# A change to a kernel

A Trainium2 kernel in raw Bass. Each change is traced through the code before it is run; then its result is given, and at the end why.

## The inputs

From the reference program:

~~~python
kernel_name = 'mk_xattn_seq_d4_seqx_r4_f4b385'
~~~

The reference program's inputs, by name, type and shape:

~~~text
x: float32 [8, 112, 256]
ctx_768: float32 [8, 375, 192]
mask_BxS_bf0: bool [8, 112]
mask_BxS2_bf0: bool [8, 375]
L0_xattn_Wq1: float32 [256, 1024]
L0_xattn_Wk1: float32 [256, 1024]
L0_xattn_Wv1: float32 [256, 1024]
L0_xattn_Wo1: float32 [1024, 256]
L0_xattn_bo1: float32 [256]
L0_xattn_Wq2: float32 [256, 1024]
L0_xattn_Wk2: float32 [192, 1024]
L0_xattn_Wv2: float32 [192, 1024]
L0_xattn_Wo2: float32 [1024, 256]
L0_xattn_bo2: float32 [256]
L0_xattn_Wp: float32 [256, 2048]
L0_xattn_bp: float32 [2048]
L0_xattn_Wf: float32 [1024, 256]
L0_xattn_bf: float32 [256]
L0_xattn_g1: float32 [256]
L0_xattn_b1: float32 [256]
L0_xattn_g2: float32 [256]
L0_xattn_b2: float32 [256]
L0_xattn_g3: float32 [256]
L0_xattn_b3: float32 [256]
L1_xattn_wq1: float32 [256, 1024]
L1_xattn_wk1: float32 [256, 1024]
L1_xattn_wv1: float32 [256, 1024]
L1_xattn_wo1: float32 [1024, 256]
L1_xattn_bo1: float32 [256]
L1_xattn_wq2: float32 [256, 1024]
L1_xattn_wk2: float32 [192, 1024]
L1_xattn_wv2: float32 [192, 1024]
L1_xattn_wo2: float32 [1024, 256]
L1_xattn_bo2: float32 [256]
L1_xattn_w_ff1: float32 [256, 2048]
L1_xattn_b_ff1: float32 [2048]
L1_xattn_w_ff2: float32 [1024, 256]
L1_xattn_b_ff2: float32 [256]
L1_xattn_ln1_g: float32 [256]
L1_xattn_ln1_b: float32 [256]
L1_xattn_ln2_g: float32 [256]
L1_xattn_ln2_b: float32 [256]
L1_xattn_ln3_g: float32 [256]
L1_xattn_ln3_b: float32 [256]
L2_xattn_Wq: float32 [256, 1024]
L2_xattn_Wk: float32 [192, 1024]
L2_xattn_Wv: float32 [192, 1024]
L2_xattn_Wo: float32 [1024, 256]
L2_xattn_bo: float32 [256]
L2_xattn_gamma: float32 [256]
L2_xattn_beta: float32 [256]
L3_xattn_ln1_w: float32 [256]
L3_xattn_ln1_b: float32 [256]
L3_xattn_qkv_w: float32 [256, 768]
L3_xattn_qkv_b: float32 [768]
L3_xattn_proj_w: float32 [256, 256]
L3_xattn_proj_b: float32 [256]
L3_xattn_ln2_w: float32 [256]
L3_xattn_ln2_b: float32 [256]
L3_xattn_q_w: float32 [256, 256]
L3_xattn_q_b: float32 [256]
L3_xattn_k_w: float32 [192, 256]
L3_xattn_k_b: float32 [256]
L3_xattn_v_w: float32 [192, 256]
L3_xattn_v_b: float32 [256]
L3_xattn_out_w: float32 [256, 256]
L3_xattn_out_b: float32 [256]
L3_xattn_ln3_w: float32 [256]
L3_xattn_ln3_b: float32 [256]
L3_xattn_mlp1_w: float32 [256, 1024]
L3_xattn_mlp1_b: float32 [1024]
L3_xattn_mlp2_w: float32 [1024, 256]
L3_xattn_mlp2_b: float32 [256]
~~~

## The kernel

This version passes the check below. Parts that the changes do not touch are left out, as marked.

~~~python
from collections import namedtuple
from contextlib import ExitStack
from itertools import zip_longest
import numpy as np
import concourse.bass as bass
from concourse import mybir
B, T, C = 8, 112, 256
S2, E = 375, 192
SP = S2 + 1
KM = S2 // 3
H = 16
PAIR = 2 * T
NPAIR = B // 2
CHUNK = 4 * T
# ... lines 15 to 18 left out
def make_stages():
    W = 1024
    L0s = dict(i=0, self_=True, small=False, ln=0, res=0, q=(0, 0, W), k=(1, 0, W), v=(2, 0, W), o=(3, 0, C),
               qscale=0.125, escale=1.0, nscale=1.0)
    L0c = dict(i=1, self_=False, small=False, ln=1, res=1, q=(4, 0, W), k=(5, 0, W), v=(0, 0, W), o=(1, 0, C),
               qscale=0.125, escale=1.0, nscale=1.0)
    L1s = dict(i=2, self_=True, small=False, ln=3, res=3, q=(5, 0, W), k=(0, 0, W), v=(1, 0, W), o=(2, 0, C),
               qscale=0.125, escale=1.0, nscale=1.0)
    L1c = dict(i=3, self_=False, small=False, ln=4, res=4, q=(3, 0, W), k=(4, 0, W), v=(5, 0, W), o=(0, 0, C),
# ... lines 28 to 36 stand in the diff
FFS = {1: FF(2, 3, 4, 2, 2, 0, "erf"), 3: FF(1, 2, 3, 5, 5, 16, "tanh"), 6: FF(None, 0, 1, 9, 9, 32, "erf")}
GELUS = {1: ((0, 1, 2), (3, 4, 5), (6, 7)), 3: ((0, 1, 2), (3, 4, 5), (6, 7)), 6: ((0, 1, 2, 3, 4, 5), (6, 7))}
GELU_AFTER = {1: ((1, 0), (2, 1), (3, 3)), 3: ((1, 0), (2, 1), (3, 3)), 6: ((2, 1), (3, 2))}
POOL_HID = {1: (0, 1, 2, 3, 4, 5), 3: (0, 1, 2, 3, 4, 5), 6: (0, 1, 2, 6)}
# ... lines 41 to 53 stand in the diff
Ev = namedtuple("Ev", "kind s b i m", defaults=(0, 0, 0, 0))
PIECES = ("q", "qk", "k", "v", "ta", "tb", "wo", "ff2", "lnt", "ffg", "ffa")
class Shape:
    def __init__(self, st):
        self.G = 4 if st.self_ else 1
        self.NU = H // self.G
        self.GS = 2 if st.self_ and not st.small else 4
# ... lines 61 to 66 stand in the diff
        self.krows = T if st.self_ else KM
        self.VH = H * self.M // 512
        self.NO = 1 if st.small else 2
        self.per = self.NS // self.NO
    def heads(self, u):
        if self.G == 1:
            return [(u // self.HPT, u % self.HPT)]
        if self.HPT == 2:
            return [(4 * (u // 2) + j, u % 2) for j in range(4)]
        return [(j, u) for j in range(4)]
    def units(self, i):
        return range(self.GS * i, self.GS * (i + 1))
    def beside(self, i):
# ... lines 80 to 86 stand in the diff
NCROSS = {(s, b): B * n + b for n, s in enumerate(CROSS) for b in range(B)}
UNITS = [(s, b, u) for s in range(7) for b in range(B) for u in range(SHAPES[s].NU)]
# ... lines 89 to 118 left out
def chunks_of(e):
    s, t = e.s, e.i
    if e.kind in ("lnt", "ta", "tb"):
        return []
    if e.kind in ("ffg", "ffa"):
        item = FF_ITEMS[s][1 if e.kind == "ffg" else 0]
        return [(item, t // 4), (item, 2 + t // 4)]
    if e.kind == "ff2":
# ... lines 127 to 133 stand in the diff
def split(s, b):
    return s in (1, 3, 4) and b > 1
def joined(s, b):
    return s in (1, 3, 4) and 0 < b < B
def values_joined(s, b, o):
    return s in (1, 3, 4) and 0 < b < B - o
def beside_ring(e):
    return e.kind == "v" and e.m == 1 and values_joined(e.s, e.b, e.i)
# ... lines 142 to 144 left out
def fill(s, b, i):
    st, sh = STAGES[s], SHAPES[s]
    pr, odd, last = b // 2, b % 2, b == B - 1
    out = []
    if st.self_ and not st.small:
# ... lines 150 to 166 left out
        if i == 0 and b >= 2:
            out.append(Ev("lnt", st.ln + 1, b - 2))
# ... lines 169 to 181 stand in the diff
            out.append(Ev("tb", s, b - 2))
        if b == 2:
# ... lines 184 to 189 left out
    if not st.small:
# ... lines 191 to 202 left out
        if i in (1, 2):
            out += [Ev("v", s, b, 1, m) for m in (() if i == 1 and values_joined(s, b, 1) else (0, 1) if i == 1 else (2,))]
        if last and s in FFS:
# ... lines 206 to 212 stand in the diff
            elif opened:
                out.append(Ev("wo", s - 1, B - 1))
# ... lines 215 to 227 left out
    if b == 0 and i == 0:
        out += [Ev("v", s, 0, 0, 2), Ev("wo", 5, B - 3), Ev("ta", 5, B - 2), Ev("lnt", st.ln, B - 4), Ev("tb", 5, B - 2)]
# ... lines 230 to 241 stand in the diff
        if i == 1:
            out.append(Ev("lnt", st.ln + 1, b - 2))
# ... lines 244 to 266 left out
    order = [Ev("lnt", 0, 0), Ev("lnt", 0, 1)] + [Ev("qk", 0, 0, t) for t in range(5)]
    scored, held = [], []
# ... lines 269 to 297 left out
        scored = [Ev("trans", d.s, d.b, u) for u in SHAPES[d.s].units(d.i)]
# ... lines 299 to 337 left out
    if e.kind in ("q", "ql", "k") and e.s < 6 and split(e.s, e.b if e.kind == "k" else 2 * e.b) and (engine == "pool" or e.kind == "ql"):
        return LATER
    return AHEAD.get(e.kind, 0.)
def duration(engine, e):
    k = e.kind
    st = STAGES[e.s] if k in ("set", "trans", "av", "v", "wo", "scores", "norm", "ao") else None
    if engine == "sp":
# ... lines 345 to 357 stand in the diff
    if engine == "act":
# ... lines 359 to 372 left out
        return dict(tb=.74, qk=.76, w=.6, q=.35, ffg=.62, ctx=.9, lnt=.45, k=.5)[k]
    if engine == "dve":
# ... lines 375 to 379 left out
            return .7
# ... lines 381 to 387 stand in the diff
    return [e for e in pieces if e.kind in ("k", "v") and (e.s, e.b) == (s, b)]
def plan():
    pe = tensor_order()
    pieces = [e for e in pe if e.kind in PIECES]
    item_pieces = {}
    for e in pieces:
        for item, _ in chunks_of(e):
# ... lines 395 to 405 left out
    after, late, ready_at = {}, {}, {}
    def task(engine, e, *needs, late_by=None, not_before=0.):
        after[engine, e] = [n for n in needs if n is not None]
        late[engine, e] = LATE[engine] if late_by is None else late_by
        ready_at[engine, e] = not_before
    def made(e):
        return "pe", joints.get(e, e)
    def evicted(e):
        if e.kind == "q" and e.s == 6:
            return "dve", e._replace(kind="ql")
        if e.kind in ("q", "v") or by_act(e):
            return "act", e
        if e.kind == "ffg" and e.b == 0:
            return "dve", e._replace(kind="raw")
        if e.kind in ("ffg", "trans") or e.kind == "qk" and (e.s == 5 and e.b or (e.s, e.b, e.i % 2) == (0, 0, 0)):
            return "act", e
        return "dve", e
# ... lines 423 to 443 left out
    for n, e in enumerate(pe):
        s, b = e.s, e.b
        needs = []
# ... lines 447 to 450 left out
        if e.kind in PIECES:
            needs += [("dve", Ev("w", i, 0, c, CHUNKS.index((i, c)))) for i, c in chunks_of(e)]
        if e.kind in ("q", "qk"):
            needs += [turned_norm(STAGES[s].ln, 2 * b + j) for j in range(2)]
        elif e.kind in ("k", "v"):
# ... lines 456 to 466 left out
        elif e.kind in ("ffg", "ffa"):
            needs += [turned_norm(FFS[s].ln, 4 * b + j) for j in range(4)]
        elif e.kind == "ff2":
            needs += splits(s, b // 4)
# ... lines 471 to 476 stand in the diff
                    needs += [("dve", Ev("ql", s, b // 2, t)) if s == 6 or split(s, b) else ("act", Ev("q", s, b // 2, t)), ("pool", Ev("k", s, b, t)) if s == 6 or split(s, b) else evicted(Ev("k", s, b, t))]
            needs += [read(unit_no(s, b, u) - 4) for u in us if unit_no(s, b, u) > 3]
# ... lines 479 to 489 left out
        task("pe", e, *needs)
        if e.kind in ("q", "v"):
# ... lines 492 to 502 stand in the diff
            r = FFS[s].res if e.kind == "ff2" else STAGES[s].res
            task("pool", Ev("xb", r, b), ("dve", Ev("hn", r, b)), ("sp", Ev("bo", r)) if r > 1 else ("sp", Ev("x", 1)),
# ... lines 505 to 520 left out
        elif e.kind in ("ffg", "ffa"):
# ... lines 522 to 555 left out
        elif e.kind == "trans":
            V = there_before(unit_no(s, b, e.i), turned_place)
# ... lines 558 to 574 left out
        needs = [(engine, Ev("ctx", 0, b - 1)) for engine in ("dve", "pool")] if b else [("dve", Ev("w", 3, 0, 3, N_FIRST - 1))]
# ... lines 576 to 584 left out
        before = [i for i in range(item) if SLOT_OF[i] == SLOT_OF[item]]
# ... lines 586 to 593 left out
        for r, kind in [(STAGES[s].res, "wo")] + ([(FFS[s].res, "ff2")] if s in FFS else []):
# ... lines 595 to 606 left out
    for key, needs in after.items():
# ... lines 608 to 611 left out
    order = {engine: [] for engine in LATE}
# ... lines 613 to 617 left out
    for _ in range(len(after)):
# ... lines 619 to 628 left out
        start, _, n, engine, e, ready = best
# ... lines 630 to 647 left out
def number(events, *kinds):
    return {e: n + 1 for n, e in enumerate(e for e in events if e.kind in kinds)}
def program(nc, x_in, ctxT, wts, lnp, bo, bff, bsm, lo_rows, mask_s, mask_x, out):
    F32, F32R, I32, U8 = mybir.dt.float32, mybir.dt.float32r, mybir.dt.int32, mybir.dt.uint8
    ACT, ALU, AX = mybir.ActivationFunctionType, mybir.AluOpType, mybir.AxisListType
    order, stats, norms = plan()
    assert stats == [(e.s, e.b) for e in order["pool"] if e.kind == "rstd"]
    piece_no = number(order["pe"], *PIECES)
    av_no = number(order["pe"], "av")
    work_no = number([e for e in order["pe"] if not beside_ring(e)], "trans", *PIECES)
    work_at = {n: e for e, n in work_no.items()}
# ... lines 659 to 664 stand in the diff
    qk5_no = number([e for e in order["act"] if e.s == 5], "qk")
    x_no = number(order["dve"], "wo", "ff2")
# ... lines 667 to 680 left out
        if e.kind in PIECES:
# ... lines 682 to 690 left out
    for engine, kind in (("act", "scores"), ("dve", "scores"), ("pool", "norm"), ("act", "trans")):
        units = [unit_no(e.s, e.b, e.i) for e in order[engine] if e.kind == kind]
        assert units == list(range(BASE[5] if kind == "norm" else BASE[6] + B * H))
    with ExitStack() as ctx:
        def sb(name, shape, dt=F32):
            return ctx.enter_context(nc.sbuf_tensor(name, shape, dt))
        def sem(name):
            return ctx.enter_context(nc.semaphore(name))
# ... lines 699 to 701 left out
        W = sb("W", [128, 6, 2, 2048], F32R)
# ... lines 703 to 707 left out
        KF = sb("KF", [128, 8, SP])
        q_place = nc.sbuf_base
        QF = sb("QF", [128, 8, PAIR])
        KF_hi = nc.alloc_sbuf_tensor_at("KF_hi", [128, 8, SP], F32R, offset=k_place)
        QF_hi = nc.alloc_sbuf_tensor_at("QF_hi", [128, 8, PAIR], F32R, offset=q_place)
        V = sb("V", [128, 3, 1024])
        place = nc.sbuf_base
        hid_hi_t, hid_lo_t = sb("hid_hi_t", [128, 8, CHUNK], F32R), sb("hid_lo_t", [128, 8, CHUNK], F32R)
        hid_hi_f = nc.alloc_sbuf_tensor_at("hid_hi_f", [128, 8 * CHUNK], F32, offset=place)
        hid_lo_f = nc.alloc_sbuf_tensor_at("hid_lo_f", [128, 8 * CHUNK], F32, offset=place + 4 * 8 * CHUNK)
        rest = nc.alloc_sbuf_tensor_at("rest", [128, 16 * CHUNK], F32R, offset=place)
        whole_f = nc.alloc_sbuf_tensor_at("whole_f", [128, 16 * CHUNK], F32, offset=place)
# ... lines 720 to 726 stand in the diff
        maskf = sb("maskf", [T, 2, SP])
        src_half = nc.alloc_sbuf_tensor_at("src_half", [128, 2, SP], F32R, offset=place)
# ... lines 729 to 734 left out
        lo_rows_sb = sb("lo_rows_sb", [128, 1])
# ... lines 736 to 744 left out
        ve, rstd, mhalf = sb("ve", [T, 4]), sb("rstd", [T, 4]), sb("mhalf", [T, 1])
        early_exp = sb("early_exp", [1, 1])
        ctx_split = nc.dram_tensor("ctx_split", [B, 128, 3 * SP], F32).ap()
        def bank(name):
            return ctx.enter_context(nc.psum_tensor(name, [128, 512], F32))
        pS = [bank("pS%d" % i) for i in range(4)]
        pO = bank("pO")
        pG = [bank("pG%d" % i) for i in range(3)]
        consts_in = sem("consts_in")
# ... lines 754 to 767 left out
        pieces = sem("pieces")
        scored = sem("scored")
# ... lines 770 to 776 left out
        attended = sem("attended")
        ao_hi, ao_lo = sem("ao_hi"), sem("ao_lo")
        ones_set, bias_in = sem("ones_set"), sem("bias_in")
        ao_out, ao_inv, ao_normed = sem("ao_out"), sem("ao_inv"), sem("ao_normed")
# ... lines 781 to 787 stand in the diff
        gelu_ready, hid_ready = sem("gelu_ready"), sem("hid_ready")
# ... lines 789 to 799 left out
        def wait(eng, s, n):
            key = (id(eng), id(s))
            if n > waited.get(key, 0):
                waited[key] = n
                eng.wait_ge(s, n)
# ... lines 805 to 819 left out
        def scored_after(s, b, i):
            return unit_no(s, b, 2 * i + 1) + 1
        def q_tile(s, b, t):
            return t + 4 * (b // 2 % 2) if STAGES[s].small else t
        def k_tile(s, b, t):
            if not STAGES[s].small:
                return t
            return t + 4 * ((b // 2 if STAGES[s].self_ else b) % 2)
# ... lines 828 to 836 stand in the diff
                return 0
# ... lines 838 to 844 stand in the diff
        def values_free(e):
# ... lines 846 to 867 left out
        def rest_free(eng, s):
            if s == 1:
                wait(eng, ctx_out, 16 * B)
            else:
                wait(eng, pieces, piece_no[Ev("ff2", 1 if s == 3 else 3, B - 1)])
        def hid_free(eng, s, t):
            if s < 6:
                rest_free(eng, s)
# ... lines 876 to 889 stand in the diff
            view = KF[0:T, a // SP, :] if buf == "KF" else (P if buf == "P" else hid_lo_f)[0:T, a:a + n]
            return view, 0 if V is None else V + 1
        def turned(U):
            buf, a, n = turned_place(U)
            V = there_before(U, turned_place)
# ... lines 895 to 899 left out
        def bank_read(eng, U):
            if U >= BASE[5]:
                wait(eng, maxed, U + 1)
            elif U >= 0:
                wait(eng, exped, U + 1)
# ... lines 905 to 908 left out
        def heads_of(view, part):
            return view.rearrange("p (h d) -> p h d", d=32)[:, :, 16 * part:16 * part + 16]
# ... lines 911 to 914 left out
        def w_view(slot, hl, col, n):
            return W[:, slot, hl, col:col + n]
# ... lines 917 to 983 left out
        def _(pe):
            def mm(o, l, r, first, last):
                return nc.tensor.matmul(o, l, r, start=first, stop=last)
            def accumulate(o, passes):
                for i, (l, r) in enumerate(passes):
                    ins = mm(o, l, r, i == 0, i == len(passes) - 1)
                return ins
# ... lines 991 to 1032 left out
            for e in order["pe"]:
# ... lines 1034 to 1066 left out
                elif e.kind == "kk":
                    n = NCROSS[s, b]
                    slot, col, ks = st.k
                    for t in range(2):
# ... lines 1071 to 1073 left out
                        ins = mm(g_bank(Ev("k", s, b, e.i + t))[:, 0:SP], lo, c, False, True)
                    if e.m:
# ... lines 1076 to 1078 left out
                        slot, col, ks = st.v
                        for m in range(2):
                            rows = slice(64 * m, 64 * m + 64)
                            c = src_half[rows, n % 2, KM:2 * KM] if m else src[rows, n % 2, 2 * SP:2 * SP + KM]
                            ins = mm(g_bank(f._replace(m=m))[0:KM, :], c, w_view(slot, 1, col + ks + o * 512, 512)[rows], False, True)
                    ins.then_inc(pieces, 4 if e.m else 2)
                elif e.kind in ("v", "vp"):
# ... lines 1086 to 1088 left out
                    if e.kind == "vp":
                        wait(pe, ao_lo, ao_no[Ev("ao", s, b - 1, e.i)])
# ... lines 1091 to 1097 stand in the diff
                        passes = []
                        for k in range(2):
                            ah, al = hT_hi[:, k, tok], hT_lo[:, k, tok]
                            passes += [(ah, wv[k][0]), (ah, wv[k][1]), (al, wv[k][0])]
                    else:
# ... lines 1103 to 1105 left out
                        passes = [(c[0], wv[0][0]), (c[0], wv[0][1]), (c[1], wv[0][0]), (c[2], wv[1][0]), (c[2], wv[1][1])]
                    if not st.self_ and values_joined(s, b, e.i) and e.m < 2:
# ... lines 1108 to 1114 stand in the diff
                    n = T if st.self_ else SP
# ... lines 1116 to 1121 stand in the diff
                                wait(pe, qk0_ready, qk0_no[Ev("qk", 0, 0, t)])
                            elif st.self_:
                                wait(pe, k_ready, k_no[Ev("qk", s, b // 2, t)])
                            else:
                                if st.small or split(s, b):
                                    wait(pe, ql_ready, ql_no[Ev("ql", s, b // 2, t)])
                                else:
                                    wait(pe, q_ready, q_no[Ev("q", s, b // 2, t)])
                                if st.small or split(s, b):
                                    wait(pe, k_split, split_no[Ev("k", s, b, t)])
                                elif Ev("k", s, b, t) in ka_no:
                                    wait(pe, ka_ready, ka_no[Ev("k", s, b, t)])
                                else:
                                    wait(pe, k_ready, k_no[Ev("k", s, b, t)])
                        bank_read(pe, unit(e, us[-1]) - 4)
                        if split(s, b):
                            for p in range(3):
                                for u in us:
                                    t, r = sh.heads(u)[0]
                                    rg = slice(rows * r, rows * (r + 1))
                                    q = queries_rest(t)[rg, qc] if p == 2 else QF_hi[rg, t, qc]
                                    k = keys_rest(t)[rg, :] if p == 1 else KF_hi[rg, t, :]
                                    ins = mm(pS[u % 4][0:T, 0:SP], q, k, p == 0, p == 2)
# ... lines 1145 to 1159 stand in the diff
                    if st.small:
                        wait(pe, exped, U + 1)
                    else:
                        pe.wait_ge(normed, U + 1)
                    for i in range(sh.G * sh.KT):
                        lhsT = probs(U)[0][:, i * sh.krows:(i + 1) * sh.krows]
                        ins = nc.tensor.transpose(g[0:sh.krows, i * T:(i + 1) * T], lhsT, ident[0:T, 0:T])
                    ins.then_inc(transposed, 1)
# ... lines 1168 to 1245 left out
        def _(act):
# ... lines 1247 to 1252 left out
            for e in order["act"]:
# ... lines 1254 to 1258 left out
                if e.kind in PIECES and e.kind != "lnt":
                    act.wait_ge(pieces, piece_no[e])
                if e.kind == "w":
# ... lines 1262 to 1266 left out
                    if before:
                        wait(act, pieces, item_last[before[-1]])
                    cols = columns(n)
                    act.activation(W[:, SLOT_OF[item], 0, cols], view[:, 0:cols.stop - cols.start], ACT.Copy).then_inc(w_hi, 1)
                elif e.kind == "q":
                    wait(act, scored, queries_free(s, b, e.i))
                    if st.small:
# ... lines 1274 to 1280 stand in the diff
                            rest_free(act, s)
                            act.activation(QF_hi[:, e.i, :], g[:, 0:PAIR], ACT.Copy, scale=st.qscale)
# ... lines 1283 to 1285 left out
                        act.activation(o, g[:, 0:PAIR], ACT.Copy, scale=st.qscale).then_inc(q_ready, 1)
                elif e.kind == "qk" and s == 0:
                    act.activation(QF[:, e.i, :], g[:, 0:PAIR], ACT.Copy, scale=st.qscale)
                    act.activation(KF[:, e.i, 0:PAIR], g[:, PAIR:2 * PAIR], ACT.Copy).then_inc(qk0_ready, 1)
# ... lines 1290 to 1292 left out
                elif e.kind == "ctx":
                    act.wait_ge(craw_in, 16 * b + 16)
                    wait(act, ctx_out, 16 * b)
                    for i in range(2):
                        ins = act.activation(cst[:, 2 * i, :], craw[:, i, :], ACT.Copy)
                    ins.then_inc(ctx_hi, 1)
# ... lines 1299 to 1305 stand in the diff
                    wait(act, scored, keys_free(s, b, e.i))
                    if split(s, b):
                        rest_free(act, s)
                    o = keys_rest(e.i, whole_f) if split(s, b) else KF[:, e.i, 0:SP]
                    act.activation(o, g[:, 0:SP], ACT.Copy).then_inc(ka_ready, 1)
                elif e.kind == "v":
                    wait(act, attended, values_free(e))
                    if s == 1 and b == 0 and e.m == 2:
                        wait(act, ctx_lo, B)
                        wait(act, ctx_lo2, B)
# ... lines 1316 to 1322 stand in the diff
                    r = U % 8
# ... lines 1324 to 1326 left out
                    for i in range(sh.G):
                        n = sh.keys
                        o = probs(U)[0][:, i * n:(i + 1) * n]
                        if st.small:
                            ins = act.activation(o, o, ACT.Exp, bias=nmax[:, r, i:i + 1], scale=-1.0 if s == 6 else 1.0)
                        else:
                            ins = act.activation(o, pS[U % 4][0:T, i * n:(i + 1) * n], ACT.Exp, bias=nmax[:, r, i:i + 1],
                                                 accum_out=rsum[:, r, i:i + 1])
                    ins.then_inc(exped, 1)
                elif e.kind == "trans":
# ... lines 1337 to 1339 left out
                    wait(act, attended, n)
# ... lines 1341 to 1375 left out
        def _(dve):
# ... lines 1377 to 1388 left out
            for e in order["dve"]:
# ... lines 1390 to 1392 left out
                if e.kind in PIECES:
                    g = g_bank(e)
                    dve.wait_ge(pieces, piece_no[e])
                if e.kind == "w":
                    n = e.m
                    item = CHUNKS[n][0]
                    cols = columns(n)
                    dve.wait_ge(w_hi, n + 1)
                    dve.tensor_tensor(W[:, SLOT_OF[item], 1, cols], raw(n)[1][:, 0:cols.stop - cols.start], W[:, SLOT_OF[item], 0, cols].bitcast(F32),
                                      ALU.subtract).then_inc(w_lo, 1)
# ... lines 1403 to 1405 left out
                elif e.kind == "k":
                    if st.small:
                        if b < 2:
# ... lines 1409 to 1415 stand in the diff
                        rest_free(dve, s)
                        dve.tensor_copy(keys_rest(e.i, whole_f), g[:, 0:SP]).then_inc(k_ready, 1)
                    else:
                        wait(dve, scored, keys_free(s, b, e.i))
                        dve.tensor_copy(KF[:, k_tile(s, b, e.i), 0:SP], g[:, 0:SP]).then_inc(k_ready, 1)
                elif e.kind == "ql":
                    f = e._replace(kind="q")
                    dve.wait_ge(q_ready, q_no[f])
                    if not st.small:
# ... lines 1425 to 1436 stand in the diff
                        dve.tensor_scalar(KF[:, t, 0:PAIR], g[:, PAIR:2 * PAIR], bsm_sb[:, 1, e.i:e.i + 1], None, ALU.add).then_inc(k_ready, 1)
                        continue
                    dve.tensor_scalar(QF[:, t, :], g[:, 0:PAIR], st.qscale, None, ALU.mult)
                    dve.tensor_copy(KF[:, t, 0:PAIR], g[:, PAIR:2 * PAIR]).then_inc(k_ready, 1)
                elif e.kind == "scores":
                    U = unit(e)
                    r = U % 8
                    dve.wait_ge(scored, U + 1)
                    ps = pS[U % 4][0:T, 0:sh.G * sh.keys]
                    if not st.small:
                        if sh.G > 1:
                            ps = ps.rearrange("p (g n) -> p g n", g=sh.G)
                        dve.tensor_reduce(nmax[:, r, 0:sh.G], ps, AX.X, ALU.max, negate=True).then_inc(maxed, 1)
                    else:
                        m = mask_no(s, b)
                        wait(dve, mask_ready, m + 1)
                        if s == 5:
                            wait(dve, pieces, piece_no[Ev("ff2", 3, B - 1)])
# ... lines 1455 to 1557 left out
        def _(pool):
# ... lines 1559 to 1567 left out
            for e in order["pool"]:
# ... lines 1569 to 1586 left out
                elif e.kind == "ones":
                    wait(pool, attended, av_no[Ev("av", 4, B - 1, 2 * e.i + 1)])
                    cols = V[0:KM, :, 512 * e.i:512 * e.i + 512]
                    for i in range(3):
                        ins = pool.memset(heads_of(cols[:, i, :], 1), 1.0)
                    ins.then_inc(ones_set, 1)
                elif e.kind == "k":
# ... lines 1594 to 1596 left out
                    else:
                        pool.wait_ge(k_ready, k_no[e])
                    if s < 6:
                        t = e.i
                        pool.tensor_scalar(KF_hi[:, t, :], keys_rest(t, whole_f), 1.0, 1.0, ALU.mult, ALU.mult).then_inc(k_part, 1)
# ... lines 1602 to 1617 stand in the diff
                    if FFS[s].value is None:
                        wait(pool, gelu_ready, gelu_no[Ev("gelu", s, 0, gelu_group(s, e.i))])
                    else:
                        pool.wait_ge(hid_ready, ffa_no[e._replace(kind="ffa")])
                    hid_free(pool, s, e.i)
                    pool.tensor_scalar(hid_hi_t[:, e.i, :], hid, 1.0, 1.0, ALU.mult, ALU.mult).then_inc(hid2_hi, 1)
                    pool.wait_ge(hid2_hi, n)
                    pool.tensor_tensor(hid_lo_t[:, e.i, :], hid, hid_hi_t[:, e.i, :].bitcast(F32), ALU.subtract).then_inc(hid2_lo, 1)
                elif e.kind == "rstd":
                    n, r = stat_no[s, b], ring((s, b))
                    pool.wait_ge(ln_ve, n)
                    pool.tensor_tensor(rstd[:, r:r + 1], ve[:, r:r + 1], mhalf[:, :], ALU.pow).then_inc(ln_rstd, 1)
                elif e.kind == "lnt":
# ... lines 1631 to 1633 left out
                    pool.tensor_scalar(hT_hi[:, :, tok], full[:, :, :], 1.0, 1.0, ALU.mult, ALU.mult).then_inc(hT_hi_ready, 1)
                    pool.wait_ge(hT_hi_ready, n - 2)
                    pool.tensor_tensor(hT_lo[:, :, tok], full[:, :, :], hT_hi[:, :, tok].bitcast(F32), ALU.subtract).then_inc(hT_ready, 1)
# ... lines 1637 to 1639 left out
                elif e.kind == "mask":
# ... lines 1641 to 1643 left out
                    if m == 0:
                        wait(pool, pieces, piece_no[Ev("v", 4, B - 1, 0, 1)])
# ... lines 1646 to 1649 left out
                    pool.tensor_scalar(mf, mask_words[:, m % 2, :].bitcast(U8)[:, 0:keys], MASKED, 1.0, ALU.mult, ALU.mult).then_inc(mask_f, 1)
# ... lines 1651 to 1653 left out
                    else:
                        pool.tensor_scalar(mf, mf, 1.0, 1.0, ALU.mult, ALU.mult).then_inc(mask_ready, 1)
def pack_weights(g):
    def k256(w):
        return w.reshape(2, 128, 1024).transpose(1, 0, 2).reshape(128, 2048)
    def k192(w):
# ... lines 1660 to 1671 stand in the diff
    def tiles(w):
        return w.reshape(2, 128, w.shape[1]).transpose(1, 0, 2).reshape(128, 2 * w.shape[1])
    L0, L1, L2, L3 = ("L%d_xattn_" % i for i in range(4))
    qkv = g[L3 + "qkv_w"]
    items = [k256(g[L0 + "Wq1"]), k256(g[L0 + "Wk1"]), k256(g[L0 + "Wv1"]), o1024(g[L0 + "Wo1"]),
             k256(g[L0 + "Wq2"]), k192(g[L0 + "Wk2"]), k192(g[L0 + "Wv2"]), o1024(g[L0 + "Wo2"]),
             k256(g[L0 + "Wp"][:, :1024]), k256(g[L0 + "Wp"][:, 1024:]), o1024(g[L0 + "Wf"]),
             k256(g[L1 + "wq1"]), k256(g[L1 + "wk1"]), k256(g[L1 + "wv1"]), o1024(g[L1 + "wo1"]),
# ... lines 1680 to 1689 stand in the diff
    import concourse.bacc as bacc
    from concourse.bass_utils import run_bass_kernel_spmd
    g = {k: np.asarray(v) for k, v in inputs.items()}
    L0, L1, L2, L3 = ("L%d_xattn_" % i for i in range(4))
# ... lines 1694 to 1700 stand in the diff
        m = np.ascontiguousarray(m).view(np.uint8)
        return np.concatenate([m, np.zeros((B, -m.shape[1] % 4), np.uint8)], 1).view(np.int32)
# ... lines 1703 to 1727 left out
~~~

## The check

Each version is built for the chip and then run in the instruction-level simulator with its race detector on. The run must end, and the outputs must be finite and agree with the reference within bounds. A version can fail by a data race, a semaphore race, a deadlock, NaN or inf, wrong values, a read of memory that it has not written, or a refusal by the build. The simulator fills memory that was never written with NaN and refuses most reads of bytes that still belong to an earlier tile. The race detector takes semaphore waits and drains, with what follows from them, as order. Queue order serves between TensorE's matmuls and transposes, except in the row-tile case below; on another engine it does not order a compute instruction's write after an earlier compute instruction's read, whatever the distance. It also counts as data races, when nothing orders them, two engines on one PSUM bank and 32-partition quadrant, reads included; two matmuls from different row tiles of one tiling mode into one bank and quadrant; and two Pool instructions in which different Q7 cores both read or both write the same 16 partitions, the cores being counted from each operand's start partition. A wait on an engine's compute instruction covers its earlier compute instructions. Most reads of SBUF or PSUM bytes last written under another tensor's name are refused, padding included.

## Change 1, to the kernel above

~~~diff
--- before.py
+++ after.py
@@ -28,9 +28,9 @@
                qscale=0.125, escale=1.0, nscale=1.0)
     L2c = dict(i=4, self_=False, small=False, ln=6, res=6, q=(4, 0, W), k=(5, 0, W), v=(0, 0, W), o=(1, 0, C),
                qscale=1.0, escale=1.0, nscale=0.125)
-    L3s = dict(i=5, self_=True, small=True, ln=7, res=7, q=(2, 0, W), k=(2, 512, W), v=(3, 0, 512), o=(3, 1024, C),
-               qscale=0.125, escale=1.0, nscale=1.0)
-    L3c = dict(i=6, self_=False, small=True, ln=8, res=8, q=(4, 0, 512), k=(5, 0, 512), v=(5, 1024, 512), o=(4, 1024, C),
+    L3s = dict(i=5, self_=True, small=True, ln=7, res=7, q=(2, 0, 512), k=(2, 256, 512), v=(2, 1024, 256), o=(3, 1024, C),
+               qscale=0.25, escale=1.0, nscale=1.0)
+    L3c = dict(i=6, self_=False, small=True, ln=8, res=8, q=(4, 0, 256), k=(5, 0, 256), v=(5, 512, 256), o=(4, 1024, C),
                qscale=1.0, escale=-0.25, nscale=1.0)
     return [Stage(**s) for s in (L0s, L0c, L1s, L1c, L2c, L3s, L3c)]
 FF = namedtuple("FF", "value gate out ln res bias act")
@@ -41,13 +41,17 @@
 FF_AT = {s: n for n, s in enumerate(sorted(FFS))}
 ITEM_OF = {
     0: dict(q=0, k=1, v=2, o=3), 1: dict(q=4, k=5, v=6, o=7), 2: dict(q=11, k=12, v=13, o=14),
-    3: dict(q=15, k=16, v=17, o=18), 4: dict(q=22, k=23, v=24, o=25), 5: dict(q=26, k=26, v=27, o=27),
+    3: dict(q=15, k=16, v=17, o=18), 4: dict(q=22, k=23, v=24, o=25), 5: dict(q=26, k=26, v=26, o=27),
     6: dict(q=28, k=29, v=29, o=28),
 }
 FF_ITEMS = {1: (8, 9, 10), 3: (19, 20, 21), 6: (None, 30, 31)}
 SLOT_OF = [0, 1, 2, 3, 4, 5, 0, 1, 2, 3, 4, 5, 0, 1, 2, 3, 4, 5, 0, 1, 2, 3, 4, 5, 0, 1, 2, 3, 4, 5, 0, 1]
 CHUNKS = [(i, c) for cs in ((0, 2), (1, 3)) for i in (0, 1) for c in cs] + \
-         [(2, c) for c in (0, 2, 1, 3)] + [(3, c) for c in range(4)] + [(i, c) for i in range(4, 32) for c in (0, 2, 1, 3)]
+         [(2, c) for c in (0, 2, 1, 3)] + [(3, c) for c in range(4)] + [(i, c) for i in range(4, 26) for c in (0, 2, 1, 3)] + \
+         [(26, 0), (26, 1), (26, 2), (27, 2), (27, 3), (28, 0), (29, 0), (29, 1), (28, 2), (28, 3)] + \
+         [(i, c) for i in (30, 31) for c in (0, 2, 1, 3)]
+SMALL_CHUNKS = {5: dict(qk=((26, 0), (26, 1)), v=((26, 2),), wo=((27, 2), (27, 3))),
+                6: dict(q=((28, 0),), k=((29, 0),), v=((29, 1),), wo=((28, 2), (28, 3)))}
 N_FIRST = 16
 N_LN = 10
 CROSS = (1, 3, 4, 6)
@@ -61,6 +65,7 @@
         self.NS = self.NU // self.GS
         self.HPT = 4 if st.small else 2
         self.NT = H // self.HPT
+        self.PT = 2 if st.small else 1
         self.M = 32 if st.small else 64
         self.keys = T if st.self_ else S2
         self.KT = 1 if st.self_ else 3
@@ -80,7 +85,7 @@
         us = self.units(i)
         return [us[c:c + self.HPT] for c in range(0, self.GS, self.HPT)]
     def tiles(self, us):
-        return sorted({t for u in us for t, _ in self.heads(u)})
+        return sorted({t // self.PT for u in us for t, _ in self.heads(u)})
 STAGES = make_stages()
 SHAPES = [Shape(s) for s in STAGES]
 BASE = [sum(B * sh.NU for sh in SHAPES[:i]) for i in range(len(SHAPES))]
@@ -127,7 +132,9 @@
         return [(FF_ITEMS[s][2], c) for c in range(4)]
     it = ITEM_OF[s]
     items = {"q": (it["q"],), "qk": (it["q"], it["k"]), "k": (it["k"],), "v": (it["v"],), "wo": (it["o"],)}[e.kind]
-    if STAGES[s].small or e.kind == "wo":
+    if STAGES[s].small:
+        return list(SMALL_CHUNKS[s][e.kind])
+    if e.kind == "wo":
         return [(i, c) for i in items for c in range(4)]
     half = t if e.kind == "v" else t // 4
     return [(i, c) for i in items for c in (half, 2 + half)]
@@ -169,13 +176,13 @@
         return out
     if st.self_:
         if pr < NPAIR - 1:
-            out += [Ev("qk", s, pr + 1, 2 * odd + j) for j in range(2)]
+            out.append(Ev("qk", s, pr + 1, odd))
             if b == 0:
                 out.append(Ev("v", s, 1))
         elif not odd:
-            out += [Ev("k", 6, 0, 0), Ev("k", 6, 0, 1), Ev("q", 6, 0, 0), Ev("k", 6, 0, 2)]
+            out += [Ev("k", 6, 0, 0), Ev("q", 6, 0, 0)]
         else:
-            out += [Ev("k", 6, 0, 3), Ev("q", 6, 0, 1), Ev("v", 6, 0, 0, 0), Ev("q", 6, 0, 2), Ev("v", 6, 0, 0, 1), Ev("q", 6, 0, 3)]
+            out += [Ev("k", 6, 0, 1), Ev("q", 6, 0, 1), Ev("v", 6, 0, 0, 0), Ev("v", 6, 0, 0, 1)]
         if b > 1:
             out.append(Ev("v", s, b))
             out.insert(1, Ev("ta", s, b - 2))
@@ -206,7 +213,7 @@
             out += [Ev("ffg", s, 0, t) for t in ((0, 1, 2), (3,), (4, 5), (6, 7))[i]]
             out += [Ev("ffa", s, 0, t) for t in ((), (0, 1, 2), (), ())[i]]
         if last and s == 4:
-            out += [Ev("qk", 5, 0, t) for t in ((0,), (1, 2), (3,), ())[i]]
+            out += [Ev("qk", 5, 0, t) for t in ((0,), (1,), (), ())[i]]
         if i == 2:
             if b:
                 out.append(Ev("wo", s, b - 1))
@@ -230,12 +237,12 @@
     if b == 0 and i == 1:
         out += [Ev("lnt", st.ln, B - 3), Ev("wo", 5, B - 2)]
     if not last:
-        keys = ((0, 1), (2,), (3,), ()) if b else ((), (0,), (1,), (2, 3))
+        keys = ((0,), (1,), (), ()) if b else ((), (0,), (1,), ())
         out += [Ev("k", s, b + 1, t) for t in keys[i]]
         if i == 1 and b > 1:
             out.append(Ev("lnt", st.ln + 1, b - 2))
-        if pr < NPAIR - 1 and i in (0, 2):
-            out.append(Ev("q", s, pr + 1, 2 * odd + i // 2))
+        if pr < NPAIR - 1 and i == 0:
+            out.append(Ev("q", s, pr + 1, odd))
         if i:
             out.append(Ev("v", s, b + 1, 0, i - 1))
     else:
@@ -345,13 +352,13 @@
         return .06
     if engine == "pe":
         if k == "set":
-            return 1.25 if st.self_ else .7 if st.small else 1.2 if split(e.s, e.b) else 1.75
+            return 1.25 if st.self_ else .65 if st.small else 1.2 if split(e.s, e.b) else 1.75
         if k == "trans":
             return .48 if st.self_ else .37
         if k == "av":
             return .9 if st.self_ else .8 if st.small else 1.5
         if k == "v":
-            return .01 if beside_ring(e) else 1.42 if st.self_ else .94 if e.m == 0 and values_joined(e.s, e.b, e.i) else 1.17
+            return .01 if beside_ring(e) else (.72 if st.self_ else .6) if st.small else 1.42 if st.self_ else .94 if e.m == 0 and values_joined(e.s, e.b, e.i) else 1.17
         if k == "wo":
             return .75 if st.small else 2.83
         return dict(ta=.48, tb=.27, q=.68, qk=1.36, k=.69 if joined(e.s, e.b) else .86, kk=.5 if e.m else .26, vp=.94, lnt=.23, ffg=1.24, ffa=1.24, ff2=2.83)[k]
@@ -381,7 +388,7 @@
         return dict(ta=.75, tb=.68, hn=.42, ql=.65, w=.58, stat=.75, k=.55, qk=.72, norm=.15, wo=1.1, ff2=1.1, lnt=.78, ctx=.5, ffa=1.65, raw=.65, hid=1.1, lnr=.4)[k]
     if k == "norm":
         return 1.2 if st.self_ else .6
-    return dict(hid=1.8, lnt=1.15, k=1.65, ones=.8, rstd=.6, ctx=.9, bq=.2, xb=.7, mask=1.)[k]
+    return dict(qm=.5, hid=1.8, lnt=1.15, k=1.65, ones=.8, rstd=.6, ctx=.9, bq=.2, xb=.7, mask=1.)[k]
 def gelu_group(s, t):
     return [t in ts for ts in GELUS[s]].index(True)
 def context_pieces(pieces, s, b):
@@ -471,6 +478,8 @@
         elif e.kind == "set":
             us = SHAPES[s].units(e.i)
             for t in SHAPES[s].tiles(us):
+                if STAGES[s].small:
+                    needs.append(("pool", Ev("qm", s, b // 2, t)))
                 if STAGES[s].self_:
                     needs.append(evicted(Ev("qk", s, b // 2, t)))
                 else:
@@ -492,11 +501,15 @@
             task("act", e, made(e))
             if e.kind == "q" and (s == 6 or split(s, 2 * b)):
                 task("dve", e._replace(kind="ql"), ("act", e))
+            if e.kind == "q" and s == 6:
+                task("pool", e._replace(kind="qm"), ("dve", e._replace(kind="ql")))
         elif e.kind == "k" and (s == 6 or split(s, b)):
             task(*evicted(e), made(e))
             task("pool", e, evicted(e))
         elif e.kind in ("qk", "k"):
             task(*evicted(e), made(e))
+            if s == 5:
+                task("pool", e._replace(kind="qm"), evicted(e))
         elif e.kind == "ta":
             task("dve", e, ("pe", e))
         elif e.kind in ("wo", "ff2"):
@@ -659,6 +672,7 @@
     q_no, v_no = number(order["act"], "q"), number(order["act"], "v")
     ql_no = number(order["dve"], "ql")
     split_no = number(order["pool"], "k")
+    qm_no = number(order["pool"], "qm")
     k_no = number(order["dve"], "k", "qk")
     ka_no = number(order["act"], "k")
     qk0_no = number([e for e in order["act"] if e.s == 0], "qk")
@@ -720,7 +734,6 @@
         AOT_hi, AOT_lo = sb("AOT_hi", [128, 8, T], F32R), sb("AOT_lo", [128, 8, T], F32R)
         P = sb("P", [128, 6 * SP])
         PT = sb("PT", [128, 4 * 3 * T])
-        kpart = [P[:, 4 * CHUNK:4 * CHUNK + SP], PT[:, 2 * CHUNK:2 * CHUNK + SP]]
         ao_raw, ao_rows = PT[:, CHUNK:2 * CHUNK], PT[0:T, 0:C]
         src = sb("src", [128, 2, 3 * SP], F32R)
         place = nc.sbuf_base
@@ -781,7 +794,7 @@
         ao_rounded, ao_split = sem("ao_rounded"), sem("ao_split")
         q_ready, k_ready, ka_ready = sem("q_ready"), sem("k_ready"), sem("ka_ready")
         v_ready = sem("v_ready")
-        ql_ready = sem("ql_ready")
+        ql_ready, qm_ready = sem("ql_ready"), sem("qm_ready")
         bq_ready, qk5_ready, qk0_ready = sem("bq_ready"), sem("qk5_ready"), sem("qk0_ready")
         k_part, k_split = sem("k_part"), sem("k_split")
         raw_ready = sem("raw_ready")
@@ -828,9 +841,9 @@
         def queries_free(s, pr, t):
             st = STAGES[s]
             if s == 5:
-                return scored_after(5, 2 * pr - 3, 1) if pr > 1 else scored_after(4, B - 1, q_tile(s, 2 * pr, t))
+                return scored_after(5, 2 * pr - 3, 1) if pr > 1 else scored_after(4, B - 1, q_tile(s, 2 * pr, 2 * t + 1))
             if s == 6:
-                return scored_after(6, 2 * pr - 3, 2 * t + 1) if pr > 1 else 0
+                return scored_after(6, 2 * pr - 3, 4 * t + 3) if pr > 1 else 0
             if pr:
                 return scored_after(s, 2 * pr - 1, t // 4 if st.self_ else t)
             if s == 0:
@@ -838,7 +851,7 @@
             return scored_after(s - 1, B - 1, t // 4 if STAGES[s - 1].self_ else t)
         def keys_free(s, b, t):
             if s == 6:
-                return scored_after(6, b - 2, 2 * t + 1) if b > 1 else 0
+                return scored_after(6, b - 2, 4 * t + 3) if b > 1 else 0
             if b:
                 return scored_after(s, b - 1, t)
             return scored_after(s - 1, B - 1, t // 4 if STAGES[s - 1].self_ else t)
@@ -876,14 +889,17 @@
                 if HID_FREE[t]:
                     wait(eng, scored, scored_after(s, B - 1, 2 * HID_FREE[t] - 1))
             else:
-                wait(eng, scored, scored_after(6, B - 1, 2 * (t - 4) + 1) if t > 3 else scored_after(6, B - 2, 7))
+                wait(eng, scored, scored_after(6, B - 1, 2 * ((t - 4) | 1) + 1) if t > 3 else scored_after(6, B - 2, 7))
         def half_free(eng, s):
             wait(eng, pieces, piece_no[Ev("wo", 5, B - 1) if s == 6 else Ev("ff2", s, 3)])
         def hidden_tiles(s, c):
             return (hid_hi_2, hid_lo_2, hid_lo_2f) if s == 6 and c else (hid_hi_t, hid_lo_t, hid_lo_f)
-        def query_parts(b, t):
-            i = q_tile(6, b, t)
-            return [hid_lo_t[:, i, n * PAIR + b % 2 * T:n * PAIR + (b % 2 + 1) * T] for n in range(2)]
+        def query_part(b, t, lo):
+            a = lo * PAIR + b % 2 * T
+            return hid_lo_t[:, q_tile(6, b, t), a:a + T]
+        def head_rows(sh, t, r):
+            rows = 128 // sh.HPT
+            return slice(rows * r, rows * r + (16 if sh.PT == 2 and t % 2 == 0 else rows))
         def probs(U):
             buf, a, n = probs_place(U)
             V = there_before(U, probs_place)
@@ -1091,7 +1107,8 @@
                         work_start(f)
                         g = g_bank(f)
                     slot, col, ks = st.v
-                    wv = [[w_view(slot, hl, col + k * ks + e.i * 512, 512) for hl in range(2)] for k in range(2)]
+                    cols = 256 if st.small else 512
+                    wv = [[w_view(slot, hl, col + k * ks + e.i * 512, cols) for hl in range(2)] for k in range(2)]
                     if st.self_:
                         wait(pe, hT_ready, hT_no[Ev("lnt", st.ln, b)])
                         tok = slice(b * T, (b + 1) * T)
@@ -1108,7 +1125,7 @@
                         for i, (l, r) in enumerate(passes[:4]):
                             mm(g[0:sh.krows, :], l, r, i == 0, False)
                     else:
-                        accumulate(g[0:sh.krows, :], passes).then_inc(pieces, 1)
+                        accumulate(g[0:sh.krows, 0:cols], passes).then_inc(pieces, 1)
                 elif e.kind == "set":
                     qc = slice(b % 2 * T, (b % 2 + 1) * T)
                     kc = qc if st.self_ else slice(0, SP)
@@ -1116,6 +1133,8 @@
                     rows = 128 // sh.HPT
                     for us in sh.beside(e.i):
                         for t in sh.tiles(us):
+                            if st.small:
+                                wait(pe, qm_ready, qm_no[Ev("qm", s, b // 2, t)])
                             if s == 5 and b > 1:
                                 wait(pe, qk5_ready, qk5_no[Ev("qk", s, b // 2, t)])
                             elif Ev("qk", s, b // 2, t) in qk0_no:
@@ -1145,15 +1164,15 @@
                         for i in range(sh.G if s < 6 and not split(s, b) else 0):
                             for u in us:
                                 t, r = sh.heads(u)[i]
-                                rg = slice(rows * r, rows * (r + 1))
-                                ins = mm(pS[u % 4][0:T, i * T:i * T + n], QF[rg, q_tile(s, b, t), qc], KF[rg, k_tile(s, b, t), kc],
+                                rg = head_rows(sh, t, r)
+                                ins = mm(pS[u % 4][0:T, i * T:i * T + n], QF[rg, q_tile(s, b, t), qc], KF[rg, k_tile(s, b, t // sh.PT * sh.PT), kc],
                                          True, True)
-                        for p in range(2 if s == 6 else 0):
+                        for p in range(3 if s == 6 else 0):
                             for u in us:
                                 t, r = sh.heads(u)[0]
-                                rg = slice(rows * r, rows * (r + 1))
-                                ins = mm(pS[u % 4][0:T, 0:SP], query_parts(b, t)[p][rg], hid_hi_t[rg, k_tile(s, b, t), 0:SP],
-                                         p == 0, p == 1)
+                                rg = head_rows(sh, t, r)
+                                ins = mm(pS[u % 4][0:T, 0:SP], query_part(b, t, p == 2)[rg],
+                                         hid_hi_t[rg, k_tile(s, b, t // 2 * 2 + (p == 1)), 0:SP], p == 0, p == 2)
                         ins.then_inc(scored, len(us))
                 elif e.kind == "trans":
                     U = unit(e)
@@ -1274,7 +1293,7 @@
                         if b < 2:
                             wait(act, pieces, piece_no[Ev("ff2", 3, B - 1)])
                             wait(act, transposed, BASE[6] if b else 0)
-                        act.activation(hid_lo_t[:, q_tile(s, 2 * b, e.i), 0:PAIR], g[:, 0:PAIR], ACT.Identity,
+                        act.activation(hid_lo_t[:, q_tile(s, 2 * b, 2 * e.i), 0:PAIR], g[:, 0:PAIR], ACT.Identity,
                                        bias=bsm_sb[:, 3, e.i:e.i + 1]).then_inc(q_ready, 1)
                     else:
                         if split(s, 2 * b):
@@ -1299,7 +1318,7 @@
                 elif e.kind == "qk":
                     wait(act, bq_ready, 1)
                     wait(act, scored, queries_free(s, b, e.i))
-                    t = q_tile(s, 2 * b, e.i)
+                    t = q_tile(s, 2 * b, 2 * e.i)
                     act.activation(QF[:, t, :], g[:, 0:PAIR], ACT.Identity, bias=bq_sb[:, e.i:e.i + 1], scale=st.qscale)
                     act.activation(KF[:, t, 0:PAIR], g[:, PAIR:2 * PAIR], ACT.Identity, bias=bsm_sb[:, 1, e.i:e.i + 1]).then_inc(qk5_ready, 1)
                 elif e.kind == "k":
@@ -1316,7 +1335,7 @@
                     slot, col = v_place(e)
                     o, ps = V[0:sh.krows, slot, col:col + 512], g[0:sh.krows, :]
                     if st.small:
-                        o, ps = heads_of(o, 0), heads_of(ps, 0)
+                        o, ps = heads_of(o, 0), ps[:, 0:256].rearrange("p (h d) -> p h d", d=16)
                     act.activation(o, ps, ACT.Copy).then_inc(v_ready, 1)
                 elif e.kind == "scores":
                     U = unit(e)
@@ -1409,7 +1428,7 @@
                             wait(dve, pieces, piece_no[Ev("ff2", 3, B - 1)])
                             wait(dve, attended, av_no[Ev("av", 5, B - 1, 0)] if b else 0)
                         wait(dve, scored, keys_free(s, b, e.i))
-                        a = k_tile(s, b, e.i) * CHUNK
+                        a = k_tile(s, b, 2 * e.i + 1) * CHUNK
                         dve.tensor_scalar(hid_hi_f[:, a:a + SP], g[:, 0:SP], bsm_sb[:, 4, e.i:e.i + 1], None, ALU.add).then_inc(k_ready, 1)
                     elif split(s, b):
                         wait(dve, scored, keys_free(s, b, e.i))
@@ -1425,12 +1444,12 @@
                         dve.tensor_tensor(queries_rest(e.i), queries_rest(e.i, whole_f), QF_hi[:, e.i, :].bitcast(F32),
                                           ALU.subtract).then_inc(ql_ready, 1)
                         continue
-                    i = q_tile(s, 2 * b, e.i)
+                    i = q_tile(s, 2 * b, 2 * e.i)
                     dve.scalar_tensor_tensor(hid_lo_t[:, i, PAIR:2 * PAIR], g_bank(f)[:, 0:PAIR], bsm_sb[:, 3, e.i:e.i + 1],
                                              hid_lo_t[:, i, 0:PAIR].bitcast(F32), ALU.add, ALU.subtract).then_inc(ql_ready, 1)
                 elif e.kind == "qk":
                     wait(dve, scored, queries_free(s, b, e.i))
-                    t = q_tile(s, 2 * b, e.i)
+                    t = q_tile(s, 2 * b, e.i * sh.PT)
                     if s == 5:
                         wait(dve, bq_ready, 1)
                         dve.tensor_scalar(QF[:, t, :], g[:, 0:PAIR], st.qscale, bq_sb[:, e.i:e.i + 1], ALU.mult, ALU.add)
@@ -1602,16 +1621,24 @@
                         pool.wait_ge(k_part, n)
                         pool.tensor_tensor(keys_rest(t), keys_rest(t, whole_f), KF_hi[:, t, :].bitcast(F32), ALU.subtract).then_inc(k_split, 1)
                         continue
-                    if n > split_no[Ev("k", 6, 0, 0)] + 1:
-                        wait(pool, k_split, n - 2)
+                    t = k_tile(s, b, 2 * e.i)
+                    whole = hid_hi_f[:, (t + 1) * CHUNK:(t + 1) * CHUNK + SP]
+                    pool.tensor_scalar(hid_hi_t[:, t, 0:SP], whole, 1.0, 1.0, ALU.mult, ALU.mult).then_inc(k_part, 1)
+                    pool.wait_ge(k_part, n)
+                    pool.tensor_tensor(hid_hi_t[:, t + 1, 0:SP], whole, hid_hi_t[:, t, 0:SP].bitcast(F32), ALU.subtract).then_inc(k_split, 1)
+                elif e.kind == "qm":
+                    t = q_tile(s, 2 * b, 2 * e.i)
+                    wait(pool, consts_in, 64)
+                    if s == 5:
+                        if b:
+                            pool.wait_ge(qk5_ready, qk5_no[e._replace(kind="qk")])
+                        else:
+                            pool.wait_ge(k_ready, k_no[e._replace(kind="qk")])
+                        o, whole = QF[:, t + 1, :], QF[:, t, :]
                     else:
-                        wait(pool, transposed, BASE[5])
-                        wait(pool, attended, av_no[Ev("av", 4, B - 1, 3)])
-                    a = k_tile(s, b, e.i) * CHUNK
-                    whole, part = hid_hi_f[:, a:a + SP], kpart[n % 2]
-                    pool.tensor_scalar(part.bitcast(F32R), whole, lo_rows_sb[:, 0:1], 1.0, ALU.mult, ALU.mult).then_inc(k_part, 1)
-                    pool.wait_ge(k_part, n)
-                    pool.tensor_tensor(hid_hi_t[:, k_tile(s, b, e.i), 0:SP], whole, part, ALU.subtract).then_inc(k_split, 1)
+                        pool.wait_ge(ql_ready, ql_no[e._replace(kind="ql")])
+                        o, whole = hid_lo_t[:, t + 1, :], hid_lo_f[:, t * CHUNK:(t + 1) * CHUNK]
+                    pool.tensor_scalar(o, whole, lo_rows_sb[:, 0:1], 1.0, ALU.mult, ALU.mult).then_inc(qm_ready, 1)
                 elif e.kind == "hid":
                     n = hid2_no[e]
                     hid = hid_lo_f[:, e.i * CHUNK:(e.i + 1) * CHUNK]
@@ -1660,12 +1687,11 @@
         return np.concatenate([w[:128], np.concatenate([w[128:], w[128:]], 0)], 1)
     def o1024(w):
         return w.reshape(8, 128, 256).transpose(1, 0, 2).reshape(128, 2048)
-    def pad_heads(w):
-        k = w.shape[0]
-        return np.concatenate([w.reshape(k, 16, 16), np.zeros((k, 16, 16), w.dtype)], 2).reshape(k, 512)
-    def twice_heads(w):
-        k = w.shape[0]
-        return np.concatenate([w.reshape(k, 16, 16)] * 2, 2).reshape(k, 512)
+    def in_pairs(w):
+        return w.reshape(-1, 2, 2, 4, 16).transpose(0, 1, 3, 2, 4).reshape(-1, 256)
+    def wide(*parts):
+        w = np.concatenate(parts, 1)
+        return np.concatenate([w, np.zeros((128, 2048 - w.shape[1]), w.dtype)], 1)
     def pad_rows(w):
         return np.concatenate([w.reshape(16, 16, 256), np.zeros((16, 16, 256), w.dtype)], 1).reshape(4, 128, 256) \
             .transpose(1, 0, 2).reshape(128, 1024)
@@ -1680,10 +1706,10 @@
              k256(g[L1 + "wq2"]), k192(g[L1 + "wk2"]), k192(g[L1 + "wv2"]), o1024(g[L1 + "wo2"]),
              k256(g[L1 + "w_ff1"][:, :1024]), k256(g[L1 + "w_ff1"][:, 1024:]), o1024(g[L1 + "w_ff2"]),
              k256(g[L2 + "Wq"]), k192(g[L2 + "Wk"]), k192(g[L2 + "Wv"]), o1024(g[L2 + "Wo"]),
-             k256(np.concatenate([twice_heads(qkv[:, :256]), twice_heads(qkv[:, 256:512])], 1)),
-             np.concatenate([tiles(pad_heads(qkv[:, 512:])), pad_rows(g[L3 + "proj_w"])], 1),
-             np.concatenate([tiles(twice_heads(g[L3 + "q_w"])), pad_rows(g[L3 + "out_w"])], 1),
-             np.concatenate([k192(twice_heads(g[L3 + "k_w"])), k192(pad_heads(g[L3 + "v_w"]))], 1),
+             wide(tiles(np.concatenate([in_pairs(qkv[:, :256]), in_pairs(qkv[:, 256:512])], 1)), tiles(qkv[:, 512:])),
+             np.concatenate([np.zeros((128, 1024), qkv.dtype), pad_rows(g[L3 + "proj_w"])], 1),
+             np.concatenate([tiles(in_pairs(g[L3 + "q_w"])), np.zeros((128, 512), qkv.dtype), pad_rows(g[L3 + "out_w"])], 1),
+             wide(k192(in_pairs(g[L3 + "k_w"])), k192(g[L3 + "v_w"])),
              k256(g[L3 + "mlp1_w"]), o1024(g[L3 + "mlp2_w"])]
     return np.stack(items)
 def kernel(**inputs):
@@ -1694,7 +1720,8 @@
     def cols(v):
         return v.reshape(-1, 128).T
     def small2(v):
-        return cols(np.concatenate([v.reshape(16, 16)] * 2, 1).reshape(512))
+        v = cols(v.reshape(2, 2, 4, 16).transpose(0, 2, 1, 3).reshape(256))
+        return np.concatenate([v, np.zeros_like(v)], 1)
     def small(v):
         return cols(np.concatenate([v.reshape(16, 16), np.zeros((16, 16), v.dtype)], 1).reshape(512))
     def words(m):
~~~

### Trace

1. Hunks in diff order.
 - Stages: L3s and L3c get narrower q/k/v offsets in W slots 2, 4 and 5, and L3s qscale becomes 0.25.
 - ITEM_OF/CHUNKS: stage 5's v moves to item 26; CHUNKS is thinned for items 26-29; SMALL_CHUNKS is new.
 - Shape: PT=2 for small stages, and tiles() divides by PT.
 - chunks_of and fill: two q/k/qk pieces instead of four.
 - duration, plan: a new pool task "qm".
 - program: qm_no and semaphore qm_ready are added; kpart is deleted.
 - queries_free, keys_free, hid_free: new indices.
 - query_part and head_rows replace query_parts.
 - v and set on PE: 256 columns; three passes in stage 6; row slices of 16 or 32.
 - act and dve: q goes to slot 2i, k whole to slot 2i+1, and v is read from 256 PSUM columns.
 - pool: k becomes a hi/lo split into two slots; qm writes slot t+1.
 - Host: in_pairs, wide, small2.

2. Do the weight columns match their chunks? Item 26 is `tiles` of 512 columns, so k=0 lies at 0..511 and k=1 at 512..1023, that is chunks 0 and 1 at 512 columns each. `q=(2, 0, 512), k=(2, 256, 512)` fit. v at 1024 with step 256 ends at 1536, which is chunk 2. Item 28: q is 2 x 256 = chunk 0, and wo starts at 1024 = chunks 2, 3. Item 29: k at 0..511 is chunk 0, v at 512..1023 is chunk 1. Slots 26→2, 27→3, 28→4 and 29→5 agree with SLOT_OF. `wide` pads item 26 from 1536 to 2048 and item 29 from 1024 to 2048. The layout closes.

3. Do head rows match? `w.reshape(-1, 2, 2, 4, 16).transpose(0, 1, 3, 2, 4)` sends head 8a+4j+r to tile a, rows 32r+16j. With t=2a+j this is head 4t+r, and `heads` gives (j,u) or (u//4, u%4), so the same numbering holds. Even t takes rows 32r..32r+15. Odd t takes all 32 rows, so its query must be zero in the first 16; that needs lo_rows to be 1 in the second 16. The lines that fill lo_rows are left out. Removed code used `lo_rows_sb` to pick the half-block that holds the low part, which is compatible.

4. Do the stage-5 matmuls collide in PSUM? For `us` = units 0..3, r = 0..3 and the banks are pS[0..3]; each row tile has its own bank. Inside one unit, i = 0..3 changes t but keeps r, so one bank sees one row tile. K of 16 starts at 32r. This closes.

5. Stage 5 queries: pair 0, e.i=0 gives t = 0; DVE writes QF[:,0] and KF[:,0] and increments k_ready. qm waits `pool.wait_ge(k_ready, k_no[...])`, reads QF[:, 0, :] and writes QF[:, 1, :], all under the name QF. For e.i=1, slots 2 and 3. Pair 1, on Act, uses slots 4..7 and waits qk5_ready. The overwrite of slot t+1 needs earlier readers done: queries_free now uses `q_tile(s, 2 * pr, 2 * t + 1)`, the later of the two slots, and qm follows the eviction that waited on it. PE waits `qm_ready` before the set. For pairs 2 and 3, `2 * pr - 3` names the last batch of pair pr-2, so the reuse closes too.

6. lo_rows_sb is read by qm after `wait(pool, consts_in, 64)`. The increments of consts_in are left out; whether 64 is its total is not shown. No finding is drawn.

7. Stage 6 keys: DVE writes `hid_hi_f[:, a:a + SP]` with a at slot 2i+1. Pool reads `whole` as hid_hi_f, the same name, and writes hid_hi_t slot t; it waits `k_part >= n`, then reads `hid_hi_t[:, t, 0:SP].bitcast(F32)` (the same tensor, retyped) and hid_hi_f slot t+1, and overwrites slot t+1 as hid_hi_t. Every read carries its writer's name. The matmul takes slot 0 as hi and 1 as lo, both from hid_hi_t. The deleted waits on transposed and attended went with kpart's P and PT bytes, which are no longer used there. Slot reuse: keys_free gives `4 * t + 3`, the last set of tile t. This closes.

8. Stage 6 queries: who writes the bytes that qm reads? For pair 0, e.i=0, Act writes `hid_lo_t[:, q_tile(s, 2 * b, 2 * e.i), 0:PAIR]`, slot 0, columns 0..223. DVE then writes `hid_lo_t[:, i, PAIR:2 * PAIR]`, slot 0, columns 224..447. Both use the tensor named hid_lo_t. qm waits ql_ready, so order is sound. It then takes `o, whole = hid_lo_t[:, t + 1, :], hid_lo_f[:, t * CHUNK:(t + 1) * CHUNK]`, which with t=0 is columns 0..447 of hid_lo_f.

9. Are hid_lo_f and hid_lo_t one tensor or two? `hid_lo_f = nc.alloc_sbuf_tensor_at("hid_lo_f", [128, 8 * CHUNK], F32, offset=place + 4 * 8 * CHUNK)` is a separate tensor laid over hid_lo_t's bytes, at place + 14336 B. The last writers of slot 0 are the two instructions of step 8, both under hid_lo_t, and ql_ready guarantees that they have run. So the Pool read goes through another tensor's name, which the check refuses. DVE's ql beside it reads the high part as `hid_lo_t[:, i, 0:PAIR].bitcast(F32)`, which keeps the name. Could a later hid_lo_f write intervene? FF hidden data and stage-5 probabilities use hid_lo_f, but an intervening write there would destroy the query itself. The refusal is on every schedule.

10. Remaining places. v: `ps[:, 0:256].rearrange("p (h d) -> p h d", d=16)` reads 16 x 16 columns that the matmul wrote over 0:cols, and the output is the 16 first columns of each 32-column head; shapes agree. The three stage-6 passes hi·hi, hi·lo, lo·hi start at p==0 and stop at p==2 in one bank per row tile. hid_free's `((t - 4) | 1)` waits for the odd partner, since both slots of a pair are read for it.

11. Forecast: stage 5's new QF path and the key split close on their waits, and the geometry agrees. The first certain fault is the Pool qm of stage 6, reading hid_lo_f over bytes last written as hid_lo_t. It is met during stage 5, when the first stage-6 query piece is prepared. The unseen consts_in total and lo_rows content are only possible faults. The simulator should refuse that read.

Verdict before the run: it reads memory that it has not written, or goes out of bounds (chance of passing: 6 in 100).

### Result

The version read memory that it had not written, or went out of bounds.

~~~text
RuntimeError: Attempt to read data for sbuf tensor hid_lo_f_55 (id: 22) accessed memory that's potentially conflicting with
  - hid_lo_t (line 710, 
~~~

## Trying a fix

Step 9 found it: `hid_lo_f_55` (id 22) is the name through which the stage-6 `qm` reads, and `hid_lo_t`, line 710 where the message is cut, is the name under which `q` and `ql` wrote. The read has to use `hid_lo_t` with a bitcast.

~~~diff
--- before.py
+++ after.py
@@ -1638,5 +1638,5 @@
                     else:
                         pool.wait_ge(ql_ready, ql_no[e._replace(kind="ql")])
-                        o, whole = hid_lo_t[:, t + 1, :], hid_lo_f[:, t * CHUNK:(t + 1) * CHUNK]
+                        o, whole = hid_lo_t[:, t + 1, :], hid_lo_t[:, t, :].bitcast(F32)
                     pool.tensor_scalar(o, whole, lo_rows_sb[:, 0:1], 1.0, ALU.mult, ALU.mult).then_inc(qm_ready, 1)
                 elif e.kind == "hid":
~~~

The slice `hid_lo_t[:, t, :]` names the same 448 columns that `q` and `ql` wrote, and the bitcast keeps the F32 input as `ql` does. Waits, counts and space stay as they are. The refusal should go. What remains is risk that the first fault hid: the left-out lines for `consts_in`, `lo_rows_sb`, the biases and the last stage's numerics have not been run past this point. Chance of passing: 82 in 100.

The patched version passed the check.

The run confirms that the `qm` read was the one refused, since the patch changes only that operand, and that no second fault stood behind it in this check; the version was not run on a chip. The program reads the same bytes after the same waits as before, so the patch satisfies the naming rule and quiets the check. It gives up no overlap and no part of the change.

## Why change 1 failed

The deciding rule is in the check: most reads of bytes last written under another tensor's name are refused, whatever waits precede them. Before the change Pool did not read the stage-6 queries, and `query_parts` took both query parts from `hid_lo_t`, the name under which Act and DVE wrote them.

From the code, a chip would get the same bits after the same wait, so only the checker objects (not run).

The trace in hindsight. Steps 8 and 9 decided it, and both hold: the writers' name in one, the reader's name in the other.

Step 9's aside that stage-5 probabilities use `hid_lo_f` rests on the left-out `probs_place`. Step 3's content of lo_rows and step 6's `consts_in` total also rested on left-out lines. The patched version keeps both uses and passes, so neither fails the check there.

To carry over. When a new instruction reads through an alias placed over another tensor, check under which name the latest writers filled those bytes; a correct semaphore wait does not satisfy this checker's name rule.
